# A change to a kernel

A Trainium2 kernel in raw Bass. Each change is traced through the code before it is run; then its result is given, and at the end why.

## The inputs

From the reference program:

~~~python
kernel_name = 'mk_adaln_attn_ffn_d1_seqx_r4_9bdb05'
~~~

The reference program's inputs, by name, type and shape:

~~~text
x: float32 [4, 512, 512]
cond_2048: float32 [4, 512]
L0_cond_W_ih: float32 [512, 1536]
L0_cond_W_hh: float32 [512, 1536]
L0_cond_b_ih: float32 [1536]
L0_cond_b_hh: float32 [1536]
L0_attn_w_q_a: float32 [512, 384]
L0_attn_q_a_ln: float32 [384]
L0_attn_w_q_b: float32 [384, 3072]
L0_attn_w_kv_a: float32 [512, 192]
L0_attn_kv_a_ln: float32 [128]
L0_attn_w_kv_b: float32 [128, 4096]
L0_attn_w_out: float32 [2048, 512]
L0_cond2_rms_weight: float32 [512]
L0_cond2_Wk: float32 [512, 512]
L0_cond2_Wo: float32 [512, 512]
L0_cond2_ln_gamma: float32 [512]
L0_cond2_ln_beta: float32 [512]
L0_ffn_W_up: float32 [2048, 512]
L0_ffn_W_gate: float32 [2048, 512]
L0_ffn_W_down: float32 [512, 2048]
~~~

## The kernel

This version passes the check below. Parts that the changes do not touch are left out, as marked.

~~~python
from contextlib import ExitStack
import concourse.bass as bass
import numpy as np
from concourse import mybir
F32 = mybir.dt.float32
F32R = mybir.dt.float32r
BF16 = mybir.dt.bfloat16
ACT = mybir.ActivationFunctionType
ALU = mybir.AluOpType
AX_X = mybir.AxisListType.X
P = 128
B, T, D = 4, 512, 512
C = D // P
G3 = 3
NH = 16
QL, KL = 384, 128
DN, DR, DV = 128, 64, 128
QC = QL // P
NT = T // P
F = 2048
FT = F // P
CH = 16
U = 8
BODIES = T // U
NG = 3
TS = P // B
TILES = T // TS
FIRST = 2
GI_BODIES = NG * (TILES - FIRST)
FOLD_BODIES = NH
TW = 4 * F // (B * NH)
NBLK, BLK = 8, T // 8
QSCALE = float(1.0 / np.sqrt(DN + DR))
# ... lines 34 to 40 stand in the diff
    gi_tiles = gi_scratch.rearrange("i b s n -> i (b s) n")
    wqk_scratch = nc.dram_tensor("wqk_scratch", [NH, P, QC * P], F32, kind="Internal").ap()
    tern_scratch = nc.dram_tensor("tern_scratch", [3, P, 4 * F], F32, kind="Internal").ap()
    with ExitStack() as ctx:
        def sem(name):
            return ctx.enter_context(nc.semaphore(name))
        def sb(stack, name, shape, dt=F32):
            return stack.enter_context(nc.sbuf_tensor(name, shape, dt))
        bank = [ctx.enter_context(nc.psum_tensor(f"bank{i}", [P, 512], F32)) for i in range(8)]
        ident = sb(ctx, "ident", [P, P])
        ones = sb(ctx, "ones", [P, P])
        minus_half = sb(ctx, "minus_half", [P, 1])
        abs_part = sb(ctx, "abs_part", [P, BODIES, 3])
        w_scale = sb(ctx, "w_scale", [P, 3])
        hist = sb(ctx, "hist", [P, B, C, T])
        x1 = hist
        att_weights = ExitStack()
        wvo = sb(att_weights, "wvo", [P, NH, D])
        gru = ExitStack()
        w_ih = sb(gru, "w_ih", [P, C, NG * 512])
        gbias = sb(gru, "gbias", [P, NG * 512])
        w_hh = sb(gru, "w_hh", [P, C, 4, G3 * P])
        gates_in = sb(gru, "gates_in", [P, 2, CH, G3 * P])
        with ExitStack() as st:
            gbias2 = sb(st, "gbias2", [P, NG * 512])
            xt_first = sb(st, "xt_first", [P, FIRST, C, P])
            gi_first = sb(st, "gi_first", [P, 2, NG * 512])
            ld_const = sem("ld_const")
            ld_wih = sem("ld_wih")
            ld_bias = sem("ld_bias")
            ld_first = sem("ld_first")
            ld_gru = sem("ld_gru")
            bias_ready = sem("bias_ready")
            first_mm = sem("first_mm")
            first_added = sem("first_added")
            first_stored = [sem("first_stored0"), sem("first_stored1")]
            with nc.Block() as block:
                @block.sync
                def _(sp):
                    for c in range(C):
                        sp.dma_start(w_ih[:, c], a["w_ih"][:, c]).then_inc(ld_wih, 16)
                        if c == 0:
                            sp.dma_start(xt_first[:], x_t[0:FIRST].rearrange("i p c n -> p i c n")
                                         ).then_inc(ld_first, 16)
                    sp.dma_start(ident[:], a["ident"]).then_inc(ld_const, 16)
                    sp.dma_start(gbias[:], a["b_ih"].to_broadcast([P, NG * 512])).then_inc(ld_bias, 16)
                    sp.dma_start(gbias2[:], a["b_hh"].to_broadcast([P, NG * 512])).then_inc(ld_bias, 16)
                    sp.dma_start(w_hh[:], a["w_hh"]).then_inc(ld_gru, 16)
                    sp.wait_ge(ld_const, 16)
                    for i in range(FIRST):
                        sp.wait_ge(first_added, i + 1)
                        sp.dma_start(gi_tiles[i], gi_first[:, i % 2]).then_inc(first_stored[i % 2], 16)
                    for u in range(2):
                        sp.wait_ge(first_stored[u], 16 * (FIRST // 2))
                @block.gpsimd
                def _(pool):
# ... lines 97 to 100 left out
                def _(pe):
                    pe.wait_ge(ld_wih, 16 * C)
                    pe.wait_ge(ld_first, 16)
                    for i in range(FIRST):
                        if i >= 2:
                            pe.wait_ge(first_added, i - 1)
                        for c in range(C):
                            for n in range(NG):
                                mm = pe.matmul(bank[3 * (i % 2) + n][:], xt_first[:, i, c], w_ih[:, c, n * 512:n * 512 + 512],
                                               start=(c == 0), stop=(c == C - 1))
                        mm.then_inc(first_mm, 1)
# ... lines 112 to 127 left out
        with gru as st:
# ... lines 129 to 132 left out
            raw = sb(st, "raw", [P, 3, TW])
# ... lines 134 to 172 left out
            with nc.Block() as block:
                @block.sync
                def _(sp):
                    sp.dma_start(b_hn[:], a["b_hn"]).then_inc(ld_gru, 16)
                    sp.dma_start(h[:], a["h0"]).then_inc(ld_gru, 16)
                    sp.dma_start(gi_out[:, 0:1], a["zero_col"]).then_inc(gi_stored, 16)
                    sp.dma_start(wqk_out[:, 0:1], a["zero_col"]).then_inc(qk_stored, 16)
                    def load_chunk(k):
                        for j in range(4):
                            sp.dma_start(gates_in[32 * j:32 * j + B, k % 2],
                                         gi_scratch[k // (TS // CH), :, bass.ds((k % (TS // CH)) * CH, CH),
                                                    j * G3 * P:(j + 1) * G3 * P]).then_inc(ld_gates, 16)
                    def load_raw(i):
                        sp.dma_start(raw[:], a["ffn"][:, :, bass.ds(i * TW, TW)].rearrange("w p n -> p w n")
# ... lines 187 to 194 left out
                    def gi_body(i):
                        common(i)
                        sp.wait_ge(gi_added, i + 2)
                        sp.dma_start(gi_tiles[FIRST + i // NG, :, bass.ds((i % NG) * 512, 512)], gi_out[:]
# ... lines 199 to 206 left out
                    with sp.Fori(0, GI_BODIES // (2 * NG)) as m:
# ... lines 208 to 215 left out
                    def fold_body(head):
                        i = head + FOLD0
                        common(i)
                        sp.wait_ge(qk_out, head + 2)
                        sp.dma_start(wqk_scratch[head], wqk_out[:]).then_inc(qk_stored, 16)
                        sp.wait_ge(vo_mm, head + 1)
                        sp.dma_start(fold_in[:], a["fold"][(head + 1) % NH]).then_inc(ld_fold, 16)
                    with sp.Fori(0, FOLD_BODIES // 2) as m:
# ... lines 224 to 226 left out
                    with sp.Fori(0, (BODIES - LAST0) // 2 - 2) as m:
# ... lines 228 to 238 left out
                def _(pool):
# ... lines 240 to 243 left out
                    with pool.Fori(0, T // 2 - 1) as i:
# ... lines 245 to 250 left out
                def _(pe):
                    def step(i, v):
# ... lines 253 to 257 left out
                        pe.matmul(bank_rn[:, 0:P], ident[:], gates[:, 0:P], start=True, stop=False,
                                  skip_group_check=True)
                        pe.matmul(bank_rn[:, P:2 * P], ident[:], b_hn[:], start=False, stop=False,
                                  skip_group_check=True)
                        pe.wait_ge(z_sig, now)
                        pe.matmul(bank_z[:, 0:P], ident[:], gates[:, P:2 * P], start=True, stop=False,
                                  skip_group_check=True)
                        for c in range(C):
                            if c % 2 == 0:
                                pe.wait_ge(ht_done[c // 2], now)
                            for j in range(4):
                                mm = pe.matmul(bank_rn[32 * j:32 * j + B, 0:2 * P], h_t[:, 32 * c:32 * c + B],
                                               w_hh[:, c, j, 0:2 * P], start=False, stop=(c == C - 1),
                                               skip_group_check=True)
                        mm.then_inc(rn_mm, 1)
                        for c in range(C):
                            for j in range(4):
                                mm = pe.matmul(bank_z[32 * j:32 * j + B, 0:P], h_t[:, 32 * c:32 * c + B],
                                               w_hh[:, c, j, 2 * P:], start=False, stop=(c == C - 1),
                                               skip_group_check=True)
                        mm.then_inc(z_mm, 1)
                    pe.wait_ge(ld_gru, 48)
                    with pe.Fori(0, GI_BODIES) as i:
                        for v in range(U):
# ... lines 282 to 285 left out
                            if 2 <= v < 2 + C:
                                c = v - 2
                                mm = pe.matmul(bank_gi[:], xt_in[:, c], w_ih[:, c, bass.ds((i % NG) * 512, 512)],
                                               start=(c == 0), stop=(c == C - 1))
                                if c == C - 1:
                                    mm.then_inc(gi_mm, 1)
                    with pe.Fori(0, FOLD_BODIES) as head:
                        for v in range(U):
                            step(head + FOLD0, v)
                            if v == 2:
                                pe.wait_ge(ld_fold, head * 16 + 16)
                                pe.wait_ge(qk_out, head + 1)
                                for m in range(QC):
                                    mm = pe.matmul(bank_qk[:, m * P:m * P + P], fold_in[:, m * P:m * P + P],
                                                   fold_in[:, QL:QL + KL], start=True, stop=True)
                                mm.then_inc(qk_mm, 1)
                            if v == 3:
                                pe.wait_ge(vo_out, head + 1)
                                pe.matmul(bank_vo[:], fold_in[:, QL + KL:QL + KL + DV], fold_in[:, QL + KL + DV:],
                                          start=True, stop=True).then_inc(vo_mm, 1)
                    with pe.Fori(LAST0, BODIES) as i:
# ... lines 307 to 309 left out
                def _(act):
# ... lines 311 to 317 left out
                    with act.Fori(0, BODIES) as i:
                        for v in range(U):
# ... lines 320 to 327 left out
                            act.activation(hist[:, :, :, t].rearrange("p b c -> p c b"),
                                           h_t[:].rearrange("p (c q) -> p c q", c=C)[:, :, 0:B],
                                           ACT.Copy).then_inc(hist_done, 1)
                @block.vector
                def _(dve):
                    def step(i, v):
# ... lines 334 to 342 left out
                        for q, half in enumerate(HALVES):
# ... lines 344 to 354 left out
                        if v == 0:
                            dve.wait_ge(ld_raw, i * 16 + 16)
                            dve.tensor_reduce(abs_part[:, i, :], raw[:], AX_X, ALU.add, apply_absolute_value=True
# ... lines 358 to 364 left out
                    for q, half in enumerate(HALVES):
# ... lines 366 to 368 left out
                    with dve.Fori(0, GI_BODIES) as i:
                        for v in range(U):
                            step(i, v)
                            if v == 6:
                                dve.wait_ge(gi_mm, i + 1)
                                dve.wait_ge(gi_stored, i * 16 + 16)
                                dve.tensor_tensor(gi_out[:], bank_gi[:], gbias[:, bass.ds((i % NG) * 512, 512)], ALU.add
                                                  ).then_inc(gi_added, 1)
                    with dve.Fori(0, FOLD_BODIES) as head:
                        for v in range(U):
                            step(head + FOLD0, v)
                            if v == 4:
                                dve.wait_ge(qk_mm, head + 1)
                                dve.wait_ge(qk_stored, head * 16 + 16)
                                dve.tensor_copy(wqk_out[:], bank_qk[:, 0:QL]).then_inc(qk_out, 1)
                            if v == 5:
                                dve.wait_ge(vo_mm, head + 1)
                                dve.tensor_copy(wvo[:, head], bank_vo[:]).then_inc(vo_out, 1)
                    with dve.Fori(LAST0, BODIES) as i:
                        for v in range(U):
                            step(i, v)
        with ExitStack() as st:
# ... lines 391 to 394 left out
            ident_bf = sb(st, "ident_bf", [P, P], BF16)
            causal = sb(st, "causal", [P, P], BF16)
# ... lines 397 to 399 left out
            rot_w = sb(st, "rot_w", [P, QL])
            rope_q = sb(st, "rope_q", [P, 2, T])
            q_raw = sb(st, "q_raw", [P, QC, T])
            q_lat = sb(st, "q_lat", [P, QC, T])
            kv_raw = sb(st, "kv_raw", [P, T])
            kv_t = sb(st, "kv_t", [P, T])
            kv_rows = sb(st, "kv_rows", [P, NT, KL])
            k_rot = sb(st, "k_rot", [P, T])
            sq = sb(st, "sq", [P, QC + 1, T])
            rms = sb(st, "rms", [P, 2, NT])
            rms_diag = sb(st, "rms_diag", [P, 2, T])
            q_t = sb(st, "q_t", [P, T])
            q_rot = sb(st, "q_rot", [P, 2, T])
            prob = sb(st, "prob", [P, 10 * P])
            prob_t = sb(st, "prob_t", [P, 10 * P])
            negmax = sb(st, "negmax", [P, NT])
            psum_row = sb(st, "psum_row", [P, NT])
            pinv = sb(st, "pinv", [P, NT])
            o_t = sb(st, "o_t", [P, NH, T])
            raw_piece = sb(st, "raw_piece", [P, 3, TW])
            below = sb(st, "below", [P, 3, TW])
            tern_piece = sb(st, "tern_piece", [P, 3, TW], F32R)
            abs_sum = sb(st, "abs_sum", [P, 3])
            limits = sb(st, "limits", [P, 2, 3])
            ld_att = sem("ld_att")
            ld_head = sem("ld_head")
            ld_rot = sem("ld_rot")
            ld_x1 = sem("ld_x1")
            lat_mm = sem("lat_mm")
            raw_done = sem("raw_done")
            rotk = sem("rotk")
            sq_done = sem("sq_done")
            ss_mm = sem("ss_mm")
            diag_done = sem("diag_done")
            spread_mm = sem("spread_mm")
            rms_a = sem("rms_a")
            lnq_scaled = sem("lnq_scaled")
            rms_b = sem("rms_b")
            lat_done = sem("lat_done")
            kdup_mm = sem("kdup_mm")
            krot_done = sem("krot_done")
            kvr_mm = sem("kvr_mm")
            kvr_done = sem("kvr_done")
            proj_mm = sem("proj_mm")
            rot_mm = sem("rot_mm")
            qt_done = sem("qt_done")
            qrot_done = sem("qrot_done")
            s_mm = sem("s_mm")
            max_done = sem("max_done")
            exp_done = sem("exp_done")
            inv_done = sem("inv_done")
            norm_done = sem("norm_done")
            tr_mm = sem("tr_mm")
            ptA = sem("ptA")
            ptB = sem("ptB")
            pv_mm = sem("pv_mm")
            o_done = sem("o_done")
            y_mm = sem("y_mm")
            abs_total = sem("abs_total")
            abs_mm = sem("abs_mm")
            limit_step = sem("limit_step")
            ld_piece = sem("ld_piece")
            below_done = sem("below_done")
# ... lines 463 to 468 stand in the diff
                    for dst, src in ((w_qa, "w_qa"), (w_kva, "w_kva"), (rope, "rope"), (rope_q, "rope_q"), (dup, "dup"),
                                     (ident_bf, "ident_bf"), (causal, "causal"), (ln_q, "ln_q"), (ln_kv, "ln_kv")):
                        sp.dma_start(dst[:], a[src]).then_inc(ld_att, 16)
                    def load_head(head):
# ... lines 473 to 485 stand in the diff
                        with sp.Fori(0, NH // 2) as pair:
                            sp.wait_ge(rot_mm, b * (NH // 2) + pair + 1)
                            load_rot((pair + 1) % (NH // 2))
                            for v in range(2):
# ... lines 490 to 503 stand in the diff
                        pe.wait_ge(ld_head, g * 16 + 16)
                        for m in range(QC):
                            mm = pe.matmul(bank[4][:], head_w[:, m * P:m * P + P], q_lat[:, m, :],
                                           start=(m == 0), stop=(m == QC - 1))
                        mm.then_inc(proj_mm, 1)
# ... lines 509 to 543 stand in the diff
                    pe.wait_ge(ld_att, 16 * 9)
                    pe.wait_ge(limit_step, 1)
                    with pe.Fori(0, B) as b:
                        for m in range(QC):
                            for c in range(C):
                                mm = pe.matmul(bank[m][:], w_qa[:, c, m * P:m * P + P], hist[:, b, c, :],
                                               start=(c == 0), stop=(c == C - 1))
                            mm.then_inc(lat_mm, 1)
                        for m in range(2):
                            for c in range(C):
                                mm = pe.matmul(bank[3 + m][:], w_kva[:, c, m * P:m * P + P], hist[:, b, c, :],
                                               start=(c == 0), stop=(c == C - 1))
                            mm.then_inc(lat_mm, 1)
                        pe.wait_ge(sq_done, b * 4 + 4)
                        for i, ms in enumerate((range(QC), range(QC, QC + 1))):
                            for q in range(NT):
                                for m in ms:
                                    mm = pe.matmul(bank[5 + i][:, q:q + 1], sq[:, m, q * P:q * P + P], ones[:, 0:1],
                                                   start=(m == ms[0]), stop=(m == ms[-1]))
                            mm.then_inc(ss_mm, 1)
                        pe.wait_ge(rotk, b + 1)
                        pe.matmul(bank[4][:], dup[:], k_rot[:], start=True, stop=True).then_inc(kdup_mm, 1)
                        for i in range(2):
                            pe.wait_ge(diag_done, b * 2 + i + 1)
                            pe.matmul(bank[6 + i][:], ones[:], rms_diag[:, i, :], start=True, stop=True
                                      ).then_inc(spread_mm, 1)
                        pe.wait_ge(lat_done, b * 4 + 4)
                        for k in range(NT):
                            tr = pe.transpose(bank[3][:, k * P:k * P + P], kv_t[:, k * P:k * P + P], ident[:])
                        tr.then_inc(kvr_mm, 1)
# ... lines 574 to 598 stand in the diff
                                mm = pe.matmul(bank[q][:], o_t[:, hd, q * P:q * P + P], wvo[:, hd, :],
                                               start=(hd == 0), stop=(hd == NH - 1))
                            mm.then_inc(y_mm, 1)
# ... lines 602 to 619 stand in the diff
                        act.wait_ge(proj_mm, g + 1)
                        act.activation(q_t[:], bank[4][:], ACT.Copy).then_inc(qt_done, 1)
# ... lines 622 to 629 stand in the diff
                    with act.Fori(0, B) as b:
                        for m in range(QC):
                            act.wait_ge(raw_done, b * 4 + m + 1)
                            act.activation(sq[:, m, :], q_raw[:, m, :], ACT.Square).then_inc(sq_done, 1)
                        act.wait_ge(raw_done, b * 4 + 4)
                        act.activation(sq[:, QC, :], kv_raw[:], ACT.Square).then_inc(sq_done, 1)
                        act.wait_ge(kdup_mm, b + 1)
                        act.activation(k_rot[:], bank[4][:], ACT.Copy).then_inc(krot_done, 1)
                        act.wait_ge(kvr_mm, b + 1)
# ... lines 639 to 683 stand in the diff
                        dve.wait_ge(ld_piece, g * 16 + 16)
                        for w in range(3):
                            ins = dve.tensor_scalar(below[:, w, :], raw_piece[:, w, :], limits[:, 1, w:w + 1], None,
                                                    ALU.is_lt)
                        ins.then_inc(below_done, 1)
                        dve.wait_ge(below_done, g + 1)
                        dve.wait_ge(tern_stored, g * 16 + 16)
                        for w in range(3):
                            ins = dve.scalar_tensor_tensor(tern_piece[:, w, :], raw_piece[:, w, :], limits[:, 0, w:w + 1],
                                                           below[:, w, :], ALU.is_gt, ALU.subtract)
                        ins.then_inc(tern_done, 1)
                    dve.tensor_reduce(abs_sum[:], abs_part[:].rearrange("p i w -> p w i"), AX_X, ALU.add
                                      ).then_inc(abs_total, 1)
                    dve.wait_ge(abs_mm, 1)
                    dve.tensor_scalar(w_scale[:], bank[7][:, 0:3], 1.0 / (D * F), TERN_EPS, ALU.mult, ALU.add
                                      ).then_inc(limit_step, 1)
                    dve.wait_ge(limit_step, 1)
                    dve.wait_ge(tern_stored, 16)
                    for i, factor in enumerate((0.5, -0.5)):
                        dve.tensor_scalar(limits[:, i, :], w_scale[:], factor, None, ALU.mult).then_inc(limit_step, 1)
                    dve.wait_ge(limit_step, 3)
                    dve.wait_ge(ld_att, 16 * 9)
                    dve.tensor_scalar(ln_q[:], ln_q[:], QSCALE, None, ALU.mult).then_inc(lnq_scaled, 1)
                    dve.wait_ge(lnq_scaled, 1)
                    with dve.Fori(0, B) as b:
                        for m in range(QC):
                            dve.wait_ge(lat_mm, b * 5 + m + 1)
                            dve.tensor_copy(q_raw[:, m, :], bank[m][:]).then_inc(raw_done, 1)
                        dve.wait_ge(lat_mm, b * 5 + 4)
                        dve.tensor_copy(kv_raw[:], bank[3][:]).then_inc(raw_done, 1)
                        dve.wait_ge(lat_mm, b * 5 + 5)
                        dve.tensor_tensor(k_rot[:], bank[4][:], rope[:], ALU.mult).then_inc(rotk, 1)
                        for i, width in enumerate((QL, KL)):
                            dve.wait_ge(ss_mm, b * 2 + i + 1)
                            dve.tensor_scalar(rms[:, i], bank[5 + i][:, 0:NT], 1.0 / width, RMS_EPS, ALU.mult, ALU.add
                                              ).then_inc(rms_a, 1)
                        dve.wait_ge(rms_b, b + 1)
                        for i in range(2):
                            for q in range(NT):
                                diag = dve.tensor_scalar(rms_diag[:, i, q * P:q * P + P], ident[:], rms[:, i, q:q + 1],
                                                         None, ALU.mult)
                            diag.then_inc(diag_done, 1)
                        dve.wait_ge(spread_mm, b * 2 + 2)
                        dve.scalar_tensor_tensor(kv_t[:], kv_raw[:], ln_kv[:, 0:1], bank[7][:], ALU.mult, ALU.mult
                                                 ).then_inc(lat_done, 1)
                        for m in range(QC):
# ... lines 730 to 747 stand in the diff
                            dve.tensor_tensor(x1[:, b, q, :], bank[q][:], x1[:, b, q, :], ALU.add).then_inc(y_done, 1)
        att_weights.close()
        tern = [sb(ctx, f"tern_{w}", [P, 4 * F], F32R) for w in ("up", "gate", "down")]
        shift = sb(ctx, "shift", [P, B, D])
        gamma_t = sb(ctx, "gamma_t", [P, C])
        beta_t = sb(ctx, "beta_t", [P, C])
        NB = B * NBLK
        with ExitStack() as st:
            wk_t = sb(st, "wk_t", [P, C, D])
            wo_t = sb(st, "wo_t", [P, C, D])
            block_sel = sb(st, "block_sel", [P, 2])
            batch_mask = sb(st, "batch_mask", [NB, B])
            batch_row = sb(st, "batch_row", [B, B * P])
            key_w = sb(st, "key_w", [NB, D])
            query = sb(st, "query", [NB, D])
            blocks_t = sb(st, "blocks_t", [P, C, NB])
            blocks = sb(st, "blocks", [NB, D])
            keys = sb(st, "keys", [NB, D])
            junk = sb(st, "junk", [NB, D])
            stat = sb(st, "stat", [NB, 8])
            row = sb(st, "row", [1, 3, NB])
            rowb = sb(st, "rowb", [1, 3, B])
            pick = sb(st, "pick", [NB, B])
            mix_t = sb(st, "mix_t", [P, C * B])
            proj = sb(st, "proj", [B, D])
            ld_c2 = sem("ld_c2")
            ld_tern = [sem(f"ld_tern{i}") for i in range(4)]
            pe_step = sem("pe_step")
            dve_step = sem("dve_step")
            act_step = sem("act_step")
            pool_step = sem("pool_step")
            with nc.Block() as block:
                @block.sync
                def _(sp):
                    for dst, src in ((wk_t[:], a["wk_t"]), (wo_t[:], a["wo_t"]), (block_sel[:], a["block_sel"]),
                                     (batch_mask[:], a["batch_mask"]), (batch_row[:], a["batch_row"]),
                                     (key_w[:], a["key_w"].to_broadcast([NB, D])),
                                     (query[:], a["query"].to_broadcast([NB, D])),
                                     (gamma_t[:], a["gamma_t"]), (beta_t[:], a["beta_t"])):
                        sp.dma_start(dst, src).then_inc(ld_c2, 16)
                    for i in range(4):
                        for w in range(2):
                            sp.dma_start(tern[w][:].bitcast(F32).rearrange("p (c e) -> p c e", c=C)[:, :, i * 512:i * 512 + 512],
                                         tern_scratch[w].rearrange("p (c e) -> p c e", c=C)[:, :, i * 512:i * 512 + 512]
                                         ).then_inc(ld_tern[i], 16)
                        sp.dma_start(tern[2][:, i * F:(i + 1) * F].bitcast(F32), tern_scratch[2][:, i * F:(i + 1) * F]
                                     ).then_inc(ld_tern[i], 16)
                @block.tensor
                def _(pe):
                    pe.wait_ge(ld_c2, 16 * 9)
                    for b in range(B):
                        for q in range(NT):
                            for c in range(C):
                                at = c * NB + b * NBLK + 2 * q
                                mm = pe.matmul(bank[0][:, at:at + 2], x1[:, b, q, c * P:c * P + P], block_sel[:],
                                               start=True, stop=True)
                    mm.then_inc(pe_step, 1)
# ... lines 805 to 807 left out
                    for c in range(C):
                        mm = pe.transpose(bank[2][0:NB, c * P:c * P + P], blocks_t[:, c, :], ident[:])
                    mm.then_inc(pe_step, 1)
# ... lines 811 to 816 left out
                    for c in range(C):
                        mm = pe.matmul(bank[5][:, c * B:c * B + B], blocks[:, c * P:c * P + P], pick[:],
                                       start=True, stop=True)
                    mm.then_inc(pe_step, 1)
                    pe.wait_ge(dve_step, 14)
                    for c in range(C):
                        mm = pe.matmul(bank[6][0:B, :], mix_t[:, c * B:c * B + B], wo_t[:, c, :],
                                       start=(c == 0), stop=(c == C - 1))
                    mm.then_inc(pe_step, 1)
                    pe.wait_ge(dve_step, 15)
                    for b in range(B):
                        mm = pe.matmul(bank[b][:], batch_row[:, b * P:b * P + P], proj[:], start=True, stop=True)
                    mm.then_inc(pe_step, 1)
# ... lines 830 to 834 left out
                def _(act):
# ... lines 836 to 838 left out
                    act.activation(row[0:1, 1, :], row[0:1, 0, :], ACT.Exp).then_inc(act_step, 1)
                @block.vector
                def _(dve):
# ... lines 842 to 862 left out
                    step(dve.tensor_reduce(rowb[0:1, 0, :], by_batch, AX_X, ALU.max))
# ... lines 864 to 866 left out
                    step(dve.tensor_reduce(rowb[0:1, 1, :], out1, AX_X, ALU.add))
# ... lines 868 to 878 left out
        with ExitStack() as st:
# ... lines 880 to 911 left out
            with nc.Block() as block:
                @block.sync
                def _(sp):
                    sp.dma_start(y_out[:, 0, 0:1], a["zero_col"]).then_inc(y_stored, 16)
                    with sp.Fori(0, B) as g:
# ... lines 917 to 920 left out
                def _(pe):
                    def expand(g, e):
# ... lines 923 to 925 left out
                        for w, out in ((up_w, up), (gate_w, gate)):
                            for c in range(C):
                                if e == 0 and w is up_w:
                                    pe.wait_ge(x_split, g * 2 * C + 2 * c + 2)
                                for half, part in enumerate((x_hi, x_lo)):
                                    mm = pe.matmul(out[:], w[:, c, e * P:e * P + P], part[:, c, :],
                                                   start=(c == 0 and half == 0), stop=(c == C - 1 and half == 1))
                        mm.then_inc(up_mm, 1)
                    def contract(g, e):
                        pe.wait_ge(hhi_done, g * FT + e + 1)
                        pe.wait_ge(hlo_done, g * FT + e + 1)
                        for half, part in enumerate((h_hi, h_lo)):
                            for q in range(NT):
                                mm = pe.matmul(bank[q][:], part[:, e % 2, q * P:q * P + P], down_w[:, e, :],
                                               start=(e == 0 and half == 0), stop=(e == FT - 1 and half == 1))
                        mm.then_inc(down_mm, 1)
                    with pe.Fori(0, B) as g:
                        pe.wait_ge(ln_step, g * LN_STEPS + LN_STEPS)
                        pe.wait_ge(hid_done, g * FT + 1)
                        for c in range(C):
                            for q in range(NT):
                                tr = pe.transpose(bank[4 + c][:, q * P:q * P + P], xn[:, q, c * P:c * P + P], ident[:])
                            tr.then_inc(xn_t, 1)
# ... lines 949 to 958 left out
                def _(act):
                    with act.Fori(0, B) as g:
# ... lines 961 to 966 left out
                        for e in range(FT):
# ... lines 968 to 975 left out
                            act.activation(h_hi[:, e % 2, :], hid[:, e % 2, :], ACT.Copy).then_inc(hhi_done, 1)
                @block.vector
                def _(dve):
# ... lines 979 to 992 left out
                    def normalise(g):
                        dve.wait_ge(rstd_done, g + 1)
                        for q in range(NT):
                            dve.tensor_scalar(xn[:, q, :], xn[:, q, :], mv[:, q, 0:1], rstd[:, q:q + 1], ALU.subtract,
                                              ALU.mult).then_inc(ln_step, 1)
# ... lines 998 to 1000 left out
                    normalise(0)
                    with dve.Fori(0, B) as g:
# ... lines 1003 to 1008 left out
                        for e in range(FT):
# ... lines 1010 to 1021 left out
                            if e == LN_AT[-1] + 2:
                                normalise(g + 1)
# ... lines 1024 to 1029 left out
                def _(pool):
                    with pool.Fori(0, B + 1) as g:
# ... lines 1032 to 1034 left out
def _tables():
    eye = np.eye(P, dtype=np.float32)
    half = np.arange(P) % DR
    to = np.concatenate([np.arange(DR), (np.arange(DR) + DR // 2) % DR])
    inv_freq = 1.0 / 10000.0 ** (np.arange(0, DR, 2, dtype=np.float32) / DR)
# ... lines 1040 to 1042 left out
    return {
# ... lines 1044 to 1047 left out
        "causal": np.where(k > q, np.float32(-1e30), np.float32(0)),
# ... lines 1049 to 1051 left out
        "zero_col": np.zeros((P, 1), np.float32),
    }
def kernel(x, cond_2048, L0_cond_W_ih, L0_cond_W_hh, L0_cond_b_ih, L0_cond_b_hh, L0_attn_w_q_a, L0_attn_q_a_ln,
# ... lines 1055 to 1071 left out
    arrays["causal"] = t["causal"].astype(ml_dtypes.bfloat16)
    arrays["ident_bf"] = t["ident"].astype(ml_dtypes.bfloat16)
# ... lines 1074 to 1086 left out
    w_qb = np32(L0_attn_w_q_b).reshape(QL, NH, DN + DR)
# ... lines 1088 to 1106 left out
    arrays["ffn"] = np.stack([tiles(np32(w).T).reshape(P, -1) for w in (L0_ffn_W_up, L0_ffn_W_gate, L0_ffn_W_down)])
# ... lines 1108 to 1115 left out
~~~

## The check

Each version is built for the chip and then run in the instruction-level simulator with its race detector on. The run must end, and the outputs must be finite and agree with the reference within bounds. A version can fail by a data race, a semaphore race, a deadlock, NaN or inf, wrong values, a read of memory that it has not written, or a refusal by the build. The simulator fills memory that was never written with NaN and refuses most reads of bytes that still belong to an earlier tile. The race detector takes semaphore waits and drains, with what follows from them, as order. Queue order serves between TensorE's matmuls and transposes, except in the row-tile case below; on another engine it does not order a compute instruction's write after an earlier compute instruction's read, whatever the distance. It also counts as data races, when nothing orders them, two engines on one PSUM bank and 32-partition quadrant, reads included; two matmuls from different row tiles of one tiling mode into one bank and quadrant; and two Pool instructions in which different Q7 cores both read or both write the same 16 partitions, the cores being counted from each operand's start partition. A wait on an engine's compute instruction covers its earlier compute instructions. Most reads of SBUF or PSUM bytes last written under another tensor's name are refused, padding included.

## Change 1, to the kernel above

~~~diff
--- before.py
+++ after.py
@@ -34,7 +34,8 @@
 RMS_EPS = 1e-6
 TERN_EPS = 1e-8
 KEY0 = [0, 128, 384, 768]
-PT0 = [0, 512, 896, 1152]
+ORDER = [1, 0, 2, 3]
+PT0 = [0, 512, 1024, 896]
 def build(nc, a):
     x_t, x_rows = a["x_t"], a["x_rows"]
     gi_scratch = nc.dram_tensor("gi_scratch", [TILES, B, TS, NG * 512], F32, kind="Internal").ap()
@@ -463,6 +464,10 @@
             tern_done = sem("tern_done")
             tern_stored = sem("tern_stored")
             y_done = sem("y_done")
+            def score_out(q):
+                return (bank[1][:, 3 * P:], bank[2][:, 0:2 * P], bank[1][:, 0:3 * P], bank[0][:])[q]
+            def turn_out(k):
+                return (bank[3][:], bank[5][:, 0:3 * P], bank[7][:, 0:2 * P], bank[5][:, 3 * P:])[k]
             with nc.Block() as block:
                 @block.sync
                 def _(sp):
@@ -473,13 +478,8 @@
                         sp.dma_start(head_w[:], wqk_scratch[head]).then_inc(ld_head, 16)
                     def load_rot(pair):
                         sp.dma_start(rot_w[:], a["w_rope"][pair]).then_inc(ld_rot, 16)
-                    def load_piece(i):
-                        sp.dma_start(raw_piece[:], a["ffn"][:, :, bass.ds(i * TW, TW)].rearrange("w p n -> p w n")
-                                     ).then_inc(ld_piece, 16)
                     load_head(0)
                     load_rot(0)
-                    load_piece(0)
-                    sp.dma_start(below[:, 0, 0:1], a["zero_col"]).then_inc(tern_stored, 16)
                     with sp.Fori(0, B) as b:
                         sp.wait_ge(lat_mm, b * 5 + 5)
                         sp.dma_start(x1[:, b], x_rows[b]).then_inc(ld_x1, 16)
@@ -490,14 +490,8 @@
                                 g = b * NH + pair * 2 + v
                                 sp.wait_ge(proj_mm, g + 1)
                                 load_head((pair * 2 + v + 1) % NH)
-                                sp.wait_ge(tern_done, g + 1)
-                                sp.dma_start(tern_scratch[:, :, bass.ds(g * TW, TW)].rearrange("w p n -> p w n"),
-                                             tern_piece[:].bitcast(F32)).then_inc(tern_stored, 16)
-                                load_piece((g + 1) % (B * NH))
                     sp.wait_ge(ld_head, 16 * (B * NH + 1))
                     sp.wait_ge(ld_rot, 16 * (B * NH // 2 + 1))
-                    sp.wait_ge(ld_piece, 16 * (B * NH + 1))
-                    sp.wait_ge(tern_stored, 16 * (B * NH + 1))
                 @block.tensor
                 def _(pe):
                     def project(g):
@@ -509,35 +503,39 @@
                     def project_rot(pair):
                         pe.wait_ge(ld_rot, pair * 16 + 16)
                         for m in range(QC):
-                            mm = pe.matmul(bank[5][:], rot_w[:, m * P:m * P + P], q_lat[:, m, :],
+                            mm = pe.matmul(bank[6][:], rot_w[:, m * P:m * P + P], q_lat[:, m, :],
                                            start=(m == 0), stop=(m == QC - 1))
                         mm.then_inc(rot_mm, 1)
                     def scores(g, v):
                         pe.wait_ge(qt_done, g + 1)
-                        pe.wait_ge(qrot_done, g + 1)
-                        for q in range(NT):
+                        pe.wait_ge(qrot_done, g + 2 - v)
+                        for q in ORDER:
                             nk = (q + 1) * P
-                            pe.matmul(bank[q][:, 0:nk], q_t[:, q * P:q * P + P], kv_t[:, 0:nk],
+                            out = score_out(q)
+                            pe.matmul(out, q_t[:, q * P:q * P + P], kv_t[:, 0:nk],
                                       start=True, stop=False, skip_group_check=True)
-                            pe.matmul(bank[q][:, q * P:nk], ident_bf[:], causal[:], start=False, stop=False,
+                            pe.matmul(out[:, q * P:nk], ident_bf[:], causal[:], start=False, stop=False,
                                       skip_group_check=True)
-                            pe.matmul(bank[q][:, 0:nk], q_rot[:, v, q * P:q * P + P], k_rot[:, 0:nk],
-                                      start=False, stop=True, skip_group_check=True).then_inc(s_mm, 1)
+                            mm = pe.matmul(out, q_rot[:, v, q * P:q * P + P], k_rot[:, 0:nk],
+                                           start=False, stop=True, skip_group_check=True)
+                            if q != 0:
+                                mm.then_inc(s_mm, 2 if q == 2 else 1)
                     def turn(g):
-                        for q in range(NT):
-                            pe.wait_ge(norm_done, g * NT + q + 1)
+                        for i, q in enumerate(ORDER):
+                            pe.wait_ge(norm_done, g * NT + i + 1)
                             for k in range(q + 1):
-                                tr = pe.transpose(bank[k][:, (q - k) * P:(q - k + 1) * P],
+                                tr = pe.transpose(turn_out(k)[:, (q - k) * P:(q - k + 1) * P],
                                                   prob[:, KEY0[q] + k * P:KEY0[q] + k * P + P], ident[:])
                         tr.then_inc(tr_mm, 1)
                     def values(g):
-                        for k in range(NT):
-                            if k % 2 == 0:
-                                pe.wait_ge(ptA, g * 2 + k // 2 + 1)
-                            else:
-                                pe.wait_ge(ptB, g * 2 + k // 2 + 1)
+                        pe.wait_ge(ptA, g * 2 + 1)
+                        for i, k in enumerate((0, 1, 3, 2)):
+                            if i == 1:
+                                pe.wait_ge(ptB, g + 1)
+                            if i == 3:
+                                pe.wait_ge(ptA, g * 2 + 2)
                             mm = pe.matmul(bank[6][:, k * P:], kv_rows[:, k, :], prob_t[:, PT0[k]:PT0[k] + (NT - k) * P],
-                                           start=(k == 0), stop=(k == NT - 1), skip_group_check=True)
+                                           start=(i == 0), stop=(i == NT - 1), skip_group_check=True)
                         mm.then_inc(pv_mm, 1)
                     pe.wait_ge(abs_total, 1)
                     pe.matmul(bank[7][:, 0:3], ones[:], abs_sum[:], start=True, stop=True).then_inc(abs_mm, 1)
@@ -574,25 +572,25 @@
                         pe.wait_ge(krot_done, b + 1)
                         project(b * NH)
                         project_rot(b * (NH // 2))
+                        pe.wait_ge(kvr_done, b + 1)
+                        scores(b * NH, 0)
                         with pe.Fori(0, NH // 2 - 1) as pair:
                             for v in range(2):
                                 g = b * NH + pair * 2 + v
-                                if v == 0:
-                                    pe.wait_ge(krot_done, b + 1)
-                                    pe.wait_ge(kvr_done, b + 1)
-                                scores(g, v)
                                 project(g + 1)
+                                if v == 1:
+                                    pe.wait_ge(o_done, g)
+                                    project_rot(b * (NH // 2) + pair + 1)
                                 turn(g)
-                                if v == 1:
-                                    project_rot(b * (NH // 2) + pair + 1)
+                                scores(g + 1, (v + 1) % 2)
                                 values(g)
-                        for v in range(2):
-                            g = b * NH + NH - 2 + v
-                            scores(g, v)
-                            if v == 0:
-                                project(g + 1)
-                            turn(g)
-                            values(g)
+                        g = b * NH + NH - 2
+                        project(g + 1)
+                        turn(g)
+                        scores(g + 1, 1)
+                        values(g)
+                        turn(g + 1)
+                        values(g + 1)
                         pe.wait_ge(o_done, b * NH + NH)
                         for q in range(NT):
                             for hd in range(NH):
@@ -602,18 +600,31 @@
                         pe.wait_ge(y_done, b * NT + NT)
                 @block.gpsimd
                 def _(pool):
+                    def load_piece(i):
+                        pool.dma_start(raw_piece[:], a["ffn"][:, :, bass.ds(i * TW, TW)].rearrange("w p n -> p w n")
+                                       ).then_inc(ld_piece, 16)
+                    load_piece(0)
+                    pool.dma_start(below[:, 0, 0:1], a["zero_col"]).then_inc(tern_stored, 16)
                     with pool.Fori(0, B) as b:
                         pool.wait_ge(rms_a, b * 2 + 2)
                         flat = rms[:].rearrange("p i q -> p (i q)")
                         pool.tensor_tensor(flat, flat, minus_half[:, 0:1].to_broadcast([P, 2 * NT]), ALU.pow
                                            ).then_inc(rms_b, 1)
+                        with pool.Fori(0, NH) as hd:
+                            g = b * NH + hd
+                            pool.wait_ge(tern_done, g + 1)
+                            pool.dma_start(tern_scratch[:, :, bass.ds(g * TW, TW)].rearrange("w p n -> p w n"),
+                                           tern_piece[:].bitcast(F32)).then_inc(tern_stored, 16)
+                            load_piece((g + 1) % (B * NH))
+                    pool.wait_ge(ld_piece, 16 * (B * NH + 1))
+                    pool.wait_ge(tern_stored, 16 * (B * NH + 1))
                 @block.scalar
                 def _(act):
                     def head(g):
-                        for q in range(NT):
+                        for i, q in enumerate(ORDER):
                             nk = (q + 1) * P
-                            act.wait_ge(max_done, g * NT + q + 1)
-                            act.activation(prob[:, KEY0[q]:KEY0[q] + nk], bank[q][:, 0:nk], ACT.Exp,
+                            act.wait_ge(max_done, g * NT + (3 if q == 0 else i + 1))
+                            act.activation(prob[:, KEY0[q]:KEY0[q] + nk], score_out(q), ACT.Exp,
                                            bias=negmax[:, q:q + 1], scale=1.0,
                                            accum_out=psum_row[:, q:q + 1]).then_inc(exp_done, 1)
                     def copy_q(g):
@@ -622,8 +633,8 @@
                     def turned(g):
                         act.wait_ge(tr_mm, g + 1)
                         for k in (0, 2):
-                            act.activation(prob_t[:, PT0[k]:PT0[k] + (NT - k) * P], bank[k][:, 0:(NT - k) * P],
-                                           ACT.Copy).then_inc(ptA, 1)
+                            act.activation(prob_t[:, PT0[k]:PT0[k] + (NT - k) * P], turn_out(k), ACT.Copy
+                                           ).then_inc(ptA, 1)
                     def keep_o(g, hd):
                         act.wait_ge(pv_mm, g + 1)
                         act.activation(o_t[:, hd, :], bank[6][:], ACT.Copy).then_inc(o_done, 1)
@@ -639,45 +650,44 @@
                         act.activation(kv_rows[:].rearrange("p k n -> p (k n)"), bank[3][:], ACT.Copy
                                        ).then_inc(kvr_done, 1)
                         copy_q(b * NH)
+                        head(b * NH)
                         with act.Fori(0, NH - 1) as hd:
                             g = b * NH + hd
-                            head(g)
                             copy_q(g + 1)
                             turned(g)
+                            head(g + 1)
                             keep_o(g, hd)
                         g = b * NH + NH - 1
-                        head(g)
                         turned(g)
                         keep_o(g, NH - 1)
                 @block.vector
                 def _(dve):
                     def head(g):
-                        def normalise(q):
+                        def normalise(i):
+                            q = ORDER[i]
                             nk = (q + 1) * P
-                            dve.wait_ge(exp_done, g * NT + q + 1)
+                            dve.wait_ge(exp_done, g * NT + i + 1)
                             dve.reciprocal(pinv[:, q:q + 1], psum_row[:, q:q + 1]).then_inc(inv_done, 1)
-                            dve.wait_ge(inv_done, g * NT + q + 1)
+                            dve.wait_ge(inv_done, g * NT + i + 1)
                             dve.tensor_scalar(prob[:, KEY0[q]:KEY0[q] + nk], prob[:, KEY0[q]:KEY0[q] + nk],
                                               pinv[:, q:q + 1], None, ALU.mult).then_inc(norm_done, 1)
-                        for q in range(NT):
-                            nk = (q + 1) * P
-                            dve.wait_ge(s_mm, g * NT + q + 1)
-                            dve.tensor_reduce(negmax[:, q:q + 1], bank[q][:, 0:nk], AX_X, ALU.max,
+                        for i, q in enumerate(ORDER):
+                            dve.wait_ge(s_mm, g * NT + i + 1)
+                            dve.tensor_reduce(negmax[:, q:q + 1], score_out(q), AX_X, ALU.max,
                                               negate=True).then_inc(max_done, 1)
-                            if q > 0:
-                                normalise(q - 1)
+                            if i > 1:
+                                normalise(i - 2)
+                        normalise(NT - 2)
                         normalise(NT - 1)
                     def turned(g):
                         dve.wait_ge(tr_mm, g + 1)
-                        for k in (1, 3):
-                            dve.tensor_copy(prob_t[:, PT0[k]:PT0[k] + (NT - k) * P], bank[k][:, 0:(NT - k) * P]
-                                            ).then_inc(ptB, 1)
+                        dve.tensor_copy(prob_t[:, PT0[1]:PT0[1] + NT * P], bank[5][:]).then_inc(ptB, 1)
                     def rotate_q(pair):
                         dve.wait_ge(rot_mm, pair + 1)
                         for v in range(2):
                             rows = slice(v * DR, v * DR + DR)
                             for i in range(2):
-                                mul = dve.tensor_tensor(q_rot[i * DR:i * DR + DR, v, :], bank[5][rows, :],
+                                mul = dve.tensor_tensor(q_rot[i * DR:i * DR + DR, v, :], bank[6][rows, :],
                                                         rope_q[rows, i, :], ALU.mult)
                             mul.then_inc(qrot_done, 1)
                     def ternary(g):
@@ -730,18 +740,21 @@
                             dve.scalar_tensor_tensor(q_lat[:, m, :], q_raw[:, m, :], ln_q[:, m:m + 1], bank[6][:],
                                                      ALU.mult, ALU.mult).then_inc(lat_done, 1)
                         rotate_q(b * (NH // 2))
+                        head(b * NH)
                         with dve.Fori(0, NH // 2 - 1) as pair:
                             for v in range(2):
                                 g = b * NH + pair * 2 + v
-                                head(g)
-                                turned(g)
                                 if v == 1:
                                     rotate_q(b * (NH // 2) + pair + 1)
+                                turned(g)
+                                head(g + 1)
                                 ternary(g)
-                        for v in range(2):
-                            head(b * NH + NH - 2 + v)
-                            turned(b * NH + NH - 2 + v)
-                            ternary(b * NH + NH - 2 + v)
+                        g = b * NH + NH - 2
+                        turned(g)
+                        head(g + 1)
+                        ternary(g)
+                        turned(g + 1)
+                        ternary(g + 1)
                         dve.wait_ge(ld_x1, b * 16 + 16)
                         for q in range(NT):
                             dve.wait_ge(y_mm, b * NT + q + 1)
~~~

### Trace

1. Hunks in order.
- Constants: `ORDER = [1, 0, 2, 3]`, `PT0 = [0, 512, 1024, 896]`.
- New `score_out`: q0 is bank1[384:512], q1 bank2[0:256], q2 bank1[0:384], q3 bank0. New `turn_out`: k0 is bank3, k1 bank5[0:384], k2 bank7[0:256], k3 bank5[384:512].
- SP loses the piece loads and stores (`ld_piece`, `tern_stored`, the wait on `tern_done`); Pool gains them in a nested loop.
- PE: `project_rot` moves to bank6, `scores` gets a new order, an increment of 2 and `qrot_done` at g+2-v, `turn` and `values` are reordered, and the schedule puts scores(g+1) before values(g).
- ACT: exp order, copies from `turn_out`, head(g+1) before keep_o(g).
- DVE: normalise two behind, one copy of bank5, rotation from bank6, head(g+1) after turned(g).

2. Shapes. q1: `out[:, 128:256]` inside 256 columns. q2: `[256:384]` of 384. q0: `[0:128]` of 128. turn for q=3,k=3 writes `turn_out(3)[:, 0:128]`; k=1 with q=3 writes [256:384] of 384. prob_t: k0 0..512, k1 512..896, k3 896..1024, k2 1024..1280. The DVE copy `prob_t[:, 512:1024]` from `bank[5][:]` places k1 then k3, as the bank holds them. All 1280 columns are written before `values` reads them.

3. Does q2's `start=True` in bank1 damage q0? It clears bits over the bank, not data, and q0's three matmuls were issued earlier; matmuls complete in program order. q0 has no later accumulation, so its sum stays. In `values`, only k0 starts and covers all 512 columns; k1, k3, k2 then add to [128:], [384:], [256:]. The sum is complete in any order.

4. Counts inside a head, g=0. PE: q1 gives s_mm=1, q0 nothing, q2 adds 2 for 3, q3 gives 4. DVE waits 1, 2, 3, 4; its wait for 2 (q0) is met only by q2's increment, so DVE does not read bank1 while PE writes it. ACT waits max_done 1 for q1, then 3 for q0, after DVE's reduces of q0 and q2 in bank1, then 3 and 4. ACT on bank2 meets DVE on bank1; ACT on bank1 meets DVE on bank0. No shared bank. The total is 4 per head, so `g * NT` holds at g=17 (68) and g=63 (252).

5. Is the increment of 2 legal? The Trainium skill's overview page lists compute semaphores as incrementing by 1. That wording could be a refusal or only the usual practice; no printed check refuses a count of 2. This remains the build risk.

6. normalise: i=2 runs index 0, i=3 runs 1, then 2 and 3. exp_done grows in ORDER, and waits `g*NT+i+1` match q=ORDER[i]; norm_done matches turn's i. Deadlock inside? DVE at i=2 needs exp_done 1, which needs only max_done 1. At i=3 exp_done 2 needs max_done 3, already given. It runs.

7. scores(g+1) overwrites banks 0..2. turn(g), earlier on PE, waits norm_done 4g+4, behind all exps and reduces of g. Preamble of b: lat_done b*4+4 lies behind DVE's copies of banks 0..2. After scores, `prob` for g+1 is written by ACT and DVE only after `tr_mm` g+1 in turned(g). negmax and psum_row follow the same chain; pinv too, since norm_done leads to tr_mm, on which DVE waits.

8. turn(g) overwrites banks 3, 5, 7. values(g-1) waited ptA 2g and ptB g, so both readers are done. First head: bank3 by `kvr_done`, bank5 and bank7 by lat_done, which follows the rms and kv_t reads. prob_t for g is written after tr_mm g+1, behind values(g-1) on PE.

9. Bank6 is the riskiest. v=0, g=2: values(2) overwrites what keep_o(1) reads. ACT order is keep_o(1), copy_q(3), turned(2); values(2) waits ptA 5 from turned(2), and that wait covers keep_o(1). v=1, g=1: `pe.wait_ge(o_done, g)` waits 1, keep_o(0); then project_rot(1) writes bank6, DVE rotates, and scores(2,0) waits qrot_done 4, both rotations of pair 1, before values(1). The tail: values(15) waits turned(15), behind keep_o(14). The first values(b*NH) follows scores' wait for g+2. For v=1 the wait g+1 is the same even total.

10. Would that cycle block? PE at g=1 needs o_done 1: ACT runs turned(0), head(1), keep_o(0). head(1) needs DVE head(1), fed by scores(1), already issued; keep_o(0) needs values(0), issued too. DVE then does ternary(0) and rotate_q(1), which needs rot_mm 2. ACT's copy_q(2) needs proj_mm 3, issued before the o_done wait. No circle. q_rot is overwritten only after rot_mm, behind scores(g) on PE.

11. q_t and bank4: project(g+1) follows scores(g), which waited qt_done g+1; copy_q(g+1) waits proj_mm g+2, behind scores(g)'s reads. Trip totals: PE scores 0, 1..14, 15; ACT head 0, 1..15; DVE head 0, 1..14, 15. Rotations 0, 1..7 on both. SP: load_rot(p+1) waits rot_mm p+1, and project_rot(p+1) comes after; load_head keeps pace with proj_mm.

12. Removed SP waits reappear on Pool. `load_piece(0)` and the zero column go first; DVE waits `tern_stored` 16 before any `below` write. g=0: tern_piece waits 16; Pool waits tern_done 1, stores (to 32), loads piece 1. g=1 waits 32, so one store is in flight at a time. The raw_piece overwrite follows tern_done, which is behind DVE's reads. g=63: piece (64)%64 gives load 65, matching the final waits of 16*65. Pool DMA touches SBUF and DRAM in F32 on both sides: no cast, no PSUM.

13. Pool order per batch: pow after rms_a b*2+2, then 16 stores. Batch 1's pow follows tern_done 16, and DVE gives it before batch 1's rms. No circle. The preamble of the next batch reuses banks 0..3 after y_done; bank4 is free by qt_done, banks 5 and 7 by ptB and ptA, bank6 by o_done.

14. Weighed up: no data race, stuck wait or wrong layout follows from the printed lines. The riskiest new access is bank6 shared by rotation and values, closed by `pe.wait_ge(o_done, g)` and `pe.wait_ge(qrot_done, g + 2 - v)`. The remaining doubt is the increment of 2. The forecast is a pass.

Verdict before the run: it passes the check (chance of passing: 87 in 100).

### Result

The version passed the check.

## Why change 1 passed

A near version failed with a data race:

~~~text
PsumBankConflict: PSUM bank conflict (core 0): PE WRITE(bank6) and the earlier DVE READ(bank6) both use PSUM bank 6, partitions 64-95, and nothing orders them: the earlier instruction is DVE instruction #4824 and engine PE is only synchronized with DVE instructions through #4822.
Prior Instruction I-3780 : DVE TensorTensor out=[dt.float32@q_rot_set+66048:[[1024, 64], [1, 512]]] in=[dt.float32@bank6_set+32768:[[512, 64], [1, 512]], dt.float32@rope_q_set+66048:[[1024, 64], [1, 512]]] op=AluOpType.mult  update:S[qrot_done]++1
[cut]
~~~

From that version to this one:

~~~diff
--- before.py
+++ after.py
@@ -509,5 +509,5 @@
                     def scores(g, v):
                         pe.wait_ge(qt_done, g + 1)
-                        pe.wait_ge(qrot_done, g + 1)
+                        pe.wait_ge(qrot_done, g + 2 - v)
                         for q in ORDER:
                             nk = (q + 1) * P
~~~

The fragile place is bank 6, which the change shares between `project_rot`/`rotate_q` and `values`. On PE at v == 1 the order is `project_rot`, `turn(g)`, `scores(g + 1, 0)`, `values(g)`. The first matmul of `values` waits only `pe.wait_ge(ptA, g * 2 + 1)`, an ACT signal. The `ptB` wait, whose DVE copy comes after `rotate_q`, stands one matmul later.

The wait inside `scores` therefore has to cover both rotations. With g=1 the call is `scores(2, 0)`, and `pe.wait_ge(qrot_done, g + 2 - v)` asks for 4, the total after both halves of pair 1. The near version's `g + 1` asked for 3, the first half alone.

The message fits: DVE #4824 reads bank6 from partition 64 (offset 32768 at row step 512) and writes q_rot at 66048, partition 64, v=1. That is the last of four multiplies, while PE is synchronized only through #4822, the last v=0 one. The PE writer is not printed; it is likely the k=0 matmul of `values(g)` with odd g. In the preamble case `scores(g + 1, 1)` already waits the full even total before `values`.

The rule, waits count and queue order across engines does not, comes from the check's text and the message. The Trainium skill's PSUM page also treats two engines on one bank and quadrant as a collision.

The trace in hindsight. The forecast was right. Step 9 decided it: `scores(2,0) waits qrot_done 4`, before `values(1)`, is exactly what the near version lacked, though the step did not say that no other wait in front of the first matmul of `values` covers `rotate_q`: the `norm_done` waits in `turn(g)` stand for DVE work before it.

Step 2 is right that all 1280 columns are written before `values` reads them, but slice by slice, not all before its first matmul. The k=0 matmul waits `ptA` g*2+1 alone, so only columns 0 to 511 are sure to be written by then; 512 to 1023 wait for `ptB` g+1, and 1024 to 1279 for `ptA` g*2+2. Each slice is written before its own read.

Step 5 left the increment of 2 open. The result shows that the build and simulator accept it here; the chip is not run.

To carry over. When a PSUM bank becomes shared between a two-part read with one increment per part and a later matmul, check that a wait before the first matmul covers both parts, and do not credit a wait placed after that matmul.
